# A change to a kernel

A Trainium2 kernel in raw Bass. Each change is traced through the code before it is run; then its result is given, and at the end why.

## The inputs

From the reference program:

~~~python
kernel_name = 'mk_gnn_resnorm_d4_gnn_r8_800c17'
~~~

The reference program's inputs, by name, type and shape:

~~~text
x: float32 [6250, 64]
src: int32 [206250]
dst: int32 [206250]
edge_attr_64: float32 [206250, 64]
edge_type_8: int32 [206250]
L0_gnn_w1: float32 [64, 64]
L0_gnn_b1: float32 [64]
L0_gnn_w2: float32 [64, 64]
L0_gnn_b2: float32 [64]
L1_gnn_fc_weight: float32 [8, 64, 64]
L1_gnn_attn_weight: float32 [8, 128, 1]
L2_gnn_eps: float32 [1]
L2_gnn_W1: float32 [64, 128]
L2_gnn_b1: float32 [128]
L2_gnn_W2: float32 [128, 64]
L2_gnn_b2: float32 [64]
L3_gnn_W_node: float32 [64, 64]
L3_gnn_W_edge: float32 [64, 64]
L3_gnn_attn_query: float32 [4, 16]
L3_gnn_attn_key: float32 [4, 16]
L3_gnn_attn_edge: float32 [4, 16]
L3_gnn_bias: float32 [64]
~~~

## The kernel

This version passes the check below. Parts that the changes do not touch are left out, as marked.

~~~python
from contextlib import ExitStack
import itertools
import concourse.bass as bass
from concourse import mybir
F32 = mybir.dt.float32
BF16 = mybir.dt.bfloat16
I32 = mybir.dt.int32
ALU = mybir.AluOpType
ACT = mybir.ActivationFunctionType
AX = mybir.AxisListType.X
PE_ONLY = (mybir.EngineType.PE,)
P = 128
N = 6250
NB = -(-N // P)
NLAST = N - (NB - 1) * P
E = 206250
T = -(-E // P)
# ... lines 18 to 23 stand in the diff
BODY = CH * SLOTS
ITERS = V // BODY
RING = 16
DEPTH = 32
QUAD = 4
EARLY = 2
HCH = 26
HSLOTS = 2
HITERS = T // (HCH * HSLOTS)
EQ = 125
PIECES = ITERS - 1
EC = E // (EQ * PIECES)
UNIT = 3
UNITS = EC // (2 * UNIT)
D = 64
R = 8
H = 4
HD = D // H
AW = 68
BANK = 512
BPB = BANK // AW
NG = NB // BPB
W1ROW = D + 1
W3ROW = H * (HD + 1) + H
# ... lines 48 to 54 stand in the diff
    def on(self, ins, k=1):
        ins.then_inc(self.sem, k)
        self.n += k
        return self.n
class Before:
    def __init__(self, sync, pool, vector):
# ... lines 61 to 65 left out
def fresh(nc, ctx):
    def sb(name, shape, dt=F32):
        return ctx.enter_context(nc.sbuf_tensor(name, shape, dt))
    def ps(name, shape, dt=F32):
        return ctx.enter_context(nc.psum_tensor(name, shape, dt))
    return sb, ps
def linked(engine, count):
    def link(ins):
        engine.wait_ge(count.sem, count.on(ins))
    return link
def along(ap, n):
    return ap.unsqueeze(2).broadcast_to([ap.shape[0], ap.shape[1], n])
def node_rows(table):
    return table.rearrange("(b p) f -> p b f", p=P)
def build(nc, x, src, dst, edge_attr, etype, w0a, b0a, w0b, b0b, fc, attn, eps2, w2a, b2a, w2b, b2b,
          wn, we, aq, ak, ae, bias3, out):
    with ExitStack() as whole:
        sb, _ = fresh(nc, whole)
        live = []
        def sem(name):
            live.append(nc.alloc_semaphore(name=name))
            return live[-1]
# ... lines 88 to 97 left out
        iota = sb("iota", [P, P])
# ... lines 99 to 116 left out
        xcur = sb("xcur", [P, NB, D])
        agg = sb("agg", [P, NB, AW])
        table0 = dram("table0", (NB * P, D))
        table1 = dram("table1", (NB * P * R, W1ROW))
        table2 = dram("table2", (NB * P, D))
# ... lines 122 to 126 left out
        spread1 = dram("spread1", (VP + 1, R))
        spread3 = dram("spread3", (VP + 1, H))
        nodes1 = dram("nodes1", (NB * P, R))
        nodes3 = dram("nodes3", (NB * P, H))
        target_d = dram("target_d", (H, VP))
        we_d = dram("we_d", (EP * H,))
# ... lines 133 to 151 left out
            after = tsb("after", [P, G, P])
# ... lines 153 to 195 left out
            hot_ready = sem("hot_ready")
# ... lines 197 to 293 left out
                        def body(i, first):
                            for s in range(HSLOTS):
                                c = i * HSLOTS + s
                                if not first:
                                    dve.wait_ge(counted, c - HSLOTS + 1)
                                for hot, part, n in ((lo_hot, lo16, P), (hi_hot, hi16, NB)):
                                    nc.vector.tensor_tensor(
                                        hot[:, s], iota_h[:, 0:n],
                                        part[:, bass.ds(c * HCH, HCH)].unsqueeze(1).broadcast_to([P, n, HCH]),
                                        ALU.is_equal).then_inc(hot_ready, 1)
# ... lines 304 to 401 left out
                        def body(i):
                            for s in range(HSLOTS):
                                pe.wait_ge(hot_ready, 2 * (i * HSLOTS + s + 1))
                                for k in range(HCH):
                                    last = nc.tensor.matmul(deg_ps[:], lo_hot[:, s, :, k], hi_hot[:, s, :, k], start=False, stop=True,
                                                            skip_group_check=True)
                                last.then_inc(counted, 1)
# ... lines 409 to 449 left out
        TOP = (NG - 1) * BANK + (BPB - 1) * AW
# ... lines 451 to 457 left out
        def keep_sums(dve, acc, summed, kept, width):
            dve.wait_ge(summed, 1 + V // QUAD)
            for b in range(NG):
                nc.vector.tensor_copy(agg[:, b * BPB:(b + 1) * BPB, 0:width],
                                      acc[:, b * BANK:b * BANK + BPB * AW].rearrange("p (b f) -> p b f", f=AW)[:, :, 0:width])\
                    .then_inc(kept, 1)
            dve.wait_ge(kept, NG)
        def edge_scores(tsb, tps):
# ... lines 466 to 468 left out
            W = UNIT * P
            C = UNIT * 2 * H
            feat = tsb("feat", [P, EC * D])
            feat_t = tsb("feat_t", [P, W])
            part = tsb("part", [P, UNITS * C])
# ... lines 474 to 477 left out
            turn = tps("turn", [P, BANK])
# ... lines 479 to 544 left out
            def tensor(pe, i, n):
# ... lines 546 to 553 left out
                for pair in range(u * UNIT, (u + 1) * UNIT):
                    last = nc.tensor.transpose(turn[:, (pair - u * UNIT) * P:(pair - u * UNIT + 1) * P], feat[:, pair * 2 * D:(pair + 1) * 2 * D], ident[:])
# ... lines 556 to 568 left out
        def gather_sum(tag, table, beside=None):
            with ExitStack() as st:
                tsb, tps = fresh(nc, st)
                more = beside(tsb, tps) if beside else None
                rows = tsb(f"rows_{tag}", [P, SLOTS, CH, D + 1])
                idx_c = tsb(f"idx_c_{tag}", [P, SLOTS, CH], I32)
                neg_c = tsb(f"neg_c_{tag}", [P, SLOTS, CH])
                hot = tsb(f"hot_{tag}", [P, DEPTH, P])
                dist = tsb(f"dist_{tag}", [P, 2, QUAD, P], BF16)
                acc = tps(f"acc_{tag}", [P, NG * BANK])
                chunk_ready = sem(f"chunk_ready_{tag}")
                gathered = [sem(f"gathered_{tag}_{s}") for s in range(SLOTS)]
                dist_ready = sem(f"dist_ready_{tag}")
                hot_ready = sem(f"hot_ready_{tag}")
                summed = sem(f"summed_{tag}")
                kept = sem(f"kept_{tag}")
                one = sem(f"one_{tag}")
                with nc.Block() as block:
                    @block.scalar
                    def _(act):
# ... lines 589 to 594 left out
                        def hots(i, s, first):
                            act.wait_ge(chunk_ready, 2 * (i * SLOTS + s + 1))
                            for k in range(0, CH, QUAD):
                                n = s * CH + k
                                if not (first and n < DEPTH):
                                    act.wait_ge(summed, 1 + i * (BODY // QUAD) + (n - DEPTH) // QUAD + 1)
                                one_hots(act, neg_c[:, s, k:k + QUAD], dist, hot, n % DEPTH, dist_ready, i * (BODY // QUAD) + n // QUAD, hot_ready)
                        AHEAD = SLOTS - 1
                        def body(i, first, second):
                            for s in range(SLOTS):
                                columns(i, s, first)
                                if s >= AHEAD:
                                    hots(i, s - AHEAD, first)
                                elif not first:
                                    hots(i - 1, s - AHEAD + SLOTS, second)
# ... lines 610 to 616 left out
                    def _(pool):
                        def body(i, first):
                            for s in range(SLOTS):
                                want = held(pool, 2 * (i * SLOTS + s + 1))
                                pool.wait_ge(one, 1)
                                pool.wait_ge(chunk_ready, want)
                                for k in range(CH):
                                    pool.indirect_dma_start(rows[:, s, k, 0:D], None, table,
                                                            bass.IndirectOffsetOnAxis(idx_c[:, s, k:k + 1], 0)).then_inc(gathered[s], 16)
                        steps(pool, body)
                    @block.vector
                    def _(dve):
                        nc.vector.memset(rows[:, :, :, D:D + 1], 1.0).then_inc(one, 1)
                        if more:
                            more.vector_first(dve)
                            with dve.Fori(1, ITERS) as i:
                                more.vector(dve, i)
                            more.vector_last(dve)
                        keep_sums(dve, acc, summed, kept, D + 1)
                    @block.tensor
                    def _(pe):
                        zero_sums(acc, summed)
                        pe.wait_ge(one, 1)
                        def body(i, first):
                            for s in range(SLOTS):
                                _, at = nc.values_load_multi_w_load_instructions(
                                    offs[0:1, bass.ds((i * SLOTS + s) * CH, CH)], engines=PE_ONLY, min_val=0, max_val=TOP)
                                pe.wait_ge(gathered[s], 16 * CH * (i + 1))
                                for k in range(CH):
                                    n = s * CH + k
                                    if more and not first:
                                        more.tensor(pe, i, n)
                                    if k % QUAD == 0:
                                        pe.wait_ge(hot_ready, i * (BODY // QUAD) + n // QUAD + 1)
                                    ins = add_visit(acc, at[k], hot[:, n % DEPTH], rows[:, s, k, :])
                                    if k % QUAD == QUAD - 1:
                                        ins.then_inc(summed, 1)
                        steps(pe, body)
                        if more:
# ... lines 656 to 665 stand in the diff
                idx_c = tsb(f"idx_c_{tag}", [P, 2, P], I32)
                neg_c = tsb(f"neg_c_{tag}", [P, 2, P])
                hot = tsb(f"hot_{tag}", [P, RING, P])
                dist = tsb(f"dist_{tag}", [P, 2, QUAD, P], BF16)
                msg = tsb(f"msg_{tag}", [P, 2, PIECE, sums])
                score = tsb(f"score_{tag}", [P, heads, P])
# ... lines 672 to 680 left out
                rise = tsb(f"rise_{tag}", [P, heads + 1])
                scale = tsb(f"scale_{tag}", [P, heads + 1])
                acc = tps(f"acc_{tag}", [P, NG * BANK])
                work = tps(f"work_{tag}", [P, BANK])
                if edge_scores is not None:
                    tile_c = tsb(f"tile_c_{tag}", [P, 2, 1], I32)
# ... lines 687 to 697 stand in the diff
                before_ready = sem(f"before_ready_{tag}")
                before_done = sem(f"before_done_{tag}")
                rise_ready = sem(f"rise_ready_{tag}")
                rise_spread = sem(f"rise_spread_{tag}")
                rise_done = sem(f"rise_done_{tag}")
                diff_ready = sem(f"diff_ready_{tag}")
                exp_ready = sem(f"exp_ready_{tag}")
                factor_ready = sem(f"factor_ready_{tag}")
                prob_done = sem(f"prob_done_{tag}")
                scaled = sem(f"scaled_{tag}")
                msg_ready = sem(f"msg_ready_{tag}")
                dist_ready = sem(f"dist_ready_{tag}")
                hot_ready = sem(f"hot_ready_{tag}")
# ... lines 711 to 725 stand in the diff
                        def columns(g, u):
                            nc.scalar.copy(idx_c[:, u], idx_tl[:, bass.ds(g * P, P)]).then_inc(chunk_ready, 1)
                            nc.scalar.copy(neg_c[:, u], neg_tl[:, bass.ds(g * P, P)]).then_inc(chunk_ready, 1)
                            if edge_scores is not None:
                                nc.scalar.copy(tile_c[:, u], tile_of[:, bass.ds(g, 1)]).then_inc(chunk_ready, 1)
                        def exps(g, first):
                            act.wait_ge(diff_ready, g + 1)
                            nc.scalar.activation(score[:], score[:], ACT.Exp).then_inc(exp_ready, 1)
# ... lines 734 to 768 stand in the diff
                            pool.wait_ge(chunk_ready, want)
                            if edge_scores is not None:
                                pool.indirect_dma_start(edge_c[:, u], None, edge_scores.rearrange("(t x) -> t x", x=P * heads),
                                                        bass.IndirectOffsetOnAxis(tile_c[:, u], 0)).then_inc(edge_in[u], 16)
                            for k in range(q0, q1):
                                pool.indirect_dma_start(rows[:, u, k, 0:row], None, table,
# ... lines 775 to 792 stand in the diff
                                ins.then_inc(chain_sem, 1)
                                dve.wait_ge(chain_sem, turn * LINKS + done[0])
                            def way(n, mneg, goes, what, into, flip, end):
                                v = (lambda a: a[:, ::-1]) if flip else (lambda a: a)
                                m = mneg[:, bass.ds(g, 1), :].rearrange("p o c -> p (o c)")
                                go = goes[0:heads, bass.ds(g, 1), P - q1 if flip else q0:P - q0 if flip else q1].rearrange("p o c -> p (o c)")
                                for h in range(heads):
                                    link(nc.vector.tensor_tensor_scan(v(local[:, h]), m, v(what[:, h]), LOW, ALU.add, ALU.max))
                                nc.vector.tensor_copy(tail[:], local[:, :, end]).then_inc(tails_ready, 1)
                                dve.wait_ge(tails_done, 2 * turn + n + 1)
                                link(nc.vector.tensor_copy(tails[:], work[0:heads, 0:P]))
                                start = LOW if flip or first else so_far[:, 0:1]
                                link(nc.vector.tensor_tensor_scan(v(state[:, q0:q1]), go, v(tails[:, q0:q1]), start, ALU.add, ALU.max))
                                if flip:
                                    link(nc.vector.memset(before[:, q1 - 1:q1], LOW))
                                    nc.vector.tensor_copy(before[:, q0:q1 - 1], state[:, q0 + 1:q1]).then_inc(before_ready, 1)
                                else:
# ... lines 810 to 814 left out
                                    nc.vector.tensor_copy(before[:, q0 + 1:q1], state[:, q0:q1 - 1]).then_inc(before_ready, 1)
                                dve.wait_ge(before_done, 2 * turn + n + 1)
# ... lines 817 to 819 left out
                            dve.wait_ge(scores_done, turn + 1)
                            link(nc.vector.tensor_tensor(score[:], work[:, 0:heads * P].rearrange("p (h c) -> p h c", h=heads),
                                                         target[:, :, bass.ds(g * P, P)], ALU.add))
                            if edge_scores is not None:
                                dve.wait_ge(edge_in[u], 16 * (uses + 1))
# ... lines 825 to 828 left out
                            nc.vector.tensor_tensor(score[:], score[:], best_b[:], ALU.subtract).then_inc(diff_ready, 1)
                            if not first:
# ... lines 831 to 833 left out
                                nc.vector.tensor_copy(rise[f, heads:heads + 1], rel_first[f, bass.ds(g, 1)]).then_inc(rise_ready, 1)
                                dve.wait_ge(rise_spread, turn)
# ... lines 836 to 839 left out
                                dve.wait_ge(factor_ready, turn)
                                dve.wait_ge(summed, 1 + P // QUAD * g + q0 // QUAD)
                                at = dve.value_load(offs[0:1, bass.ds(g * P + q0, 1)], min_val=0, max_val=TOP)
                                for h in range(heads):
                                    here = acc[:, bass.ds(at + h * part, part)]
                                    nc.vector.tensor_scalar(here, here, scale[:, h:h + 1], None, ALU.mult).then_inc(scaled, 1)
                            if first:
                                for _ in range(LINKS - done[0]):
                                    link(nc.vector.memset(tail[:], 0.0))
                            assert done[0] == LINKS
                            dve.wait_ge(prob_done, turn + 1)
                            prob = work[:, 0:heads * P].rearrange("p (h c) -> p h c", h=heads)
                            for k in range(q0, q1, PIECE):
                                m = k // PIECE % 2
                                if not (first and k < 2 * PIECE):
                                    dve.wait_ge(summed, 1 + g * (P // QUAD) + (k - PIECE) // QUAD)
                                nc.vector.tensor_tensor(
                                    msg[:, m].rearrange("p k (h d) -> p k h d", h=heads),
# ... lines 858 to 872 stand in the diff
                        pe.wait_ge(one, 1)
                        def offsets(g, lo):
                            return nc.values_load_multi_w_load_instructions(
                                offs[0:1, bass.ds(g * P + lo, CH)], engines=PE_ONLY, min_val=0, max_val=TOP)[1]
                        def body(g, u, uses, first, turn=None, q0=0, q1=P):
# ... lines 878 to 884 stand in the diff
                                last = nc.tensor.transpose(work[0:q1, h * P:(h + 1) * P], rows[:, u, 0:q1, score_at + h], ident[:])
                            last.then_inc(scores_done, 1)
                            for n in range(2):
                                want = held(pe, 2 * turn + n + 1)
                                pe.wait_ge(one, 1)
                                pe.wait_ge(tails_ready, want)
# ... lines 891 to 894 left out
                            if not first:
                                want = held(pe, turn)
                                pe.wait_ge(one, 1)
                                pe.wait_ge(rise_ready, want)
                                nc.tensor.matmul(work[:, 0:heads + 1], ones[q0:q0 + 1, :], rise[q0:q0 + 1, :], start=True, stop=True).then_inc(rise_spread, 1)
                                want = held(pe, turn)
                                pe.wait_ge(one, 1)
                                pe.wait_ge(rise_done, want)
                            pe.wait_ge(exp_ready, turn + 1)
                            for h in range(heads):
                                last = nc.tensor.transpose(work[:, h * P:(h + 1) * P], score[:, h], ident[:])
                            last.then_inc(prob_done, 1)
                            if not first:
                                pe.wait_ge(scaled, heads * turn)
# ... lines 909 to 915 stand in the diff
                                    if k % QUAD == QUAD - 1:
                                        ins.then_inc(summed, 1)
                        groups(pe, body)
        def normalise(tag, y, tmp, small, result_out=None):
            chain = Count(sem(f"norm_chain_{tag}"))
            var_ready = sem(f"var_ready_{tag}")
            std_ready = sem(f"std_ready_{tag}")
            x_ready = sem(f"x_ready_{tag}")
            x_out = sem(f"x_out_{tag}")
            mean, var, std, rstd = (small[:, n] for n in range(4))
            with nc.Block() as block:
                @block.vector
                def _(dve):
                    link = linked(dve, chain)
                    link(nc.vector.reduce_sum(mean, y[:], AX))
                    link(nc.vector.tensor_scalar(mean, mean, 1.0 / D, None, ALU.mult))
                    link(nc.vector.tensor_tensor(y[:], y[:], along(mean, D), ALU.subtract))
                    link(nc.vector.tensor_tensor(tmp[:], y[:], y[:], ALU.mult))
                    link(nc.vector.reduce_sum(var, tmp[:], AX))
                    nc.vector.tensor_scalar(var, var, 1.0 / D, EPS, ALU.mult, ALU.add).then_inc(var_ready, 1)
                    dve.wait_ge(std_ready, 1)
                    link(nc.vector.reciprocal(rstd, std))
                    nc.vector.tensor_tensor(xcur[:], y[:], along(rstd, D), ALU.mult).then_inc(x_ready, 1)
                @block.scalar
                def _(act):
                    act.wait_ge(var_ready, 1)
                    nc.scalar.sqrt(std, var).then_inc(std_ready, 1)
                @block.sync
                def _(sp):
                    if result_out is not None:
                        sp.wait_ge(x_ready, 1)
                        n = result_out(sp, x_out)
                        sp.wait_ge(x_out, n)
        def node_layer(tag, w_in, b_in, w_out, b_out, hidden, func, inputs, cols, split, nodes, edges, emit, make_weights):
            with ExitStack() as st:
# ... lines 951 to 960 left out
                square = tsb(f"square_{tag}", [P, BPB, D])
                xg = tsb(f"xg_{tag}", [P, BPB, D])
                x_t = tsb(f"x_t_{tag}", [D, BPB * P])
                small = tsb(f"small_{tag}", [P, 4, BPB])
                mean, var, std, rstd = (small[:, n] for n in range(4))
# ... lines 966 to 981 left out
                var_ready = sem(f"var_ready_{tag}")
                std_ready = sem(f"std_ready_{tag}")
                x_ready = sem(f"x_ready_{tag}")
# ... lines 985 to 991 left out
                S = len(split)
                PRODUCTS = BPB * S
                def groups(engine, body):
                    body(0, True, False)
                    with engine.Fori(1, NG - 1) as g:
                        body(g, False, False)
                    body(NG - 1, False, True)
                with nc.Block() as block:
                    @block.sync
                    def _(sp):
                        sp.dma_start(wa[:], w_in).then_inc(loaded, 16)
                        sp.dma_start(ba[:], b_in.unsqueeze(1)).then_inc(loaded, 16)
                        sp.dma_start(wb[:], w_out).then_inc(loaded, 16)
                        sp.dma_start(bb[:], b_out.partition_broadcast(P)).then_inc(loaded, 16)
                        make_weights["load"](sp, proj_in)
                        def body(g, first, last):
                            for b in range(BPB):
                                sp.wait_ge(z_kept, g * PRODUCTS + (b + 1) * S)
                                emit["store"](sp, stage, g * BPB + b, b).then_inc(staged, 16)
                        groups(sp, body)
                        sp.dma_start(node_rows(nodes), node[:]).then_inc(nodes_out, 16)
                        sp.wait_ge(staged, 16 * NB)
                        sp.wait_ge(nodes_out, 16)
                    @block.gpsimd
                    def _(pool):
                        for b in range(NB):
                            k = P if b < NB - 1 else NLAST
                            pool.wait_ge(z_kept, (b + 1) * S)
                            pool.indirect_dma_start(edges, bass.IndirectOffsetOnAxis(runstart[0:k, b:b + 1], 0), node[0:k, b, :], None)\
                                .then_inc(scattered, 16)
                        pool.wait_ge(scattered, 16 * NB)
# ... lines 1023 to 1030 left out
                            def link(ins):
                                done[0] += 1
                                ins.then_inc(chain_sem, 1)
                                dve.wait_ge(chain_sem, g * LINKS + done[0])
# ... lines 1035 to 1070 left out
                        def body(g, first, last):
                            act.wait_ge(g_done, g + 1)
                            nc.scalar.activation(g_t[:], g_ps[:, 0:BPB * P], func, bias=ba[:, 0:1]).then_inc(gt_ready, 1)
                            if not first:
                                keep(g - 1, EARLY, second(g))
                            act.wait_ge(var_ready, g + 1)
                            nc.scalar.sqrt(std, var).then_inc(std_ready, 1)
                            if not first:
                                keep(g - 1, LATE, second(g))
# ... lines 1080 to 1145 left out
        def target_rows(tag, cols, heads, nodes, edges, target, parts, by_relation):
            def make(tsb, tps, spare):
                W = V // parts
# ... lines 1149 to 1180 left out
                def vector(dve):
                    link = linked(dve, chain)
                    dve.wait_ge(first_in, 16)
                    for k in range(parts):
# ... lines 1185 to 1187 left out
                        for r in range(cols):
                            spread = starts[:, :, r] if by_relation else part[:, r]
                            link(nc.vector.tensor_tensor_scan(spread, inside[:, k * W:(k + 1) * W], starts[:, :, r], first[:, r:r + 1], ALU.mult, ALU.add))
                            last = nc.vector.tensor_copy(first[:, r:r + 1], spread[:, W - 1:W])
                            if by_relation or r < cols - 1:
                                link(last)
                        if by_relation:
                            link(nc.vector.scalar_tensor_tensor(part[:, 0], et_s[:], 0.0, starts[:, :, 0], ALU.is_equal, ALU.mult))
                            for r in range(1, R):
                                link(nc.vector.scalar_tensor_tensor(pick, et_s[:], float(r), starts[:, :, r], ALU.is_equal, ALU.mult))
                                last = nc.vector.tensor_tensor(part[:, 0], part[:, 0], pick, ALU.add)
# ... lines 1199 to 1205 left out
        with ExitStack() as st:
# ... lines 1207 to 1217 left out
            chain = Count(sem("runstart_chain"))
# ... lines 1219 to 1236 left out
                def _(act):
                    act.wait_ge(deg_ready, 1)
                    nc.scalar.sqrt(root[:], deg[:]).then_inc(root_ready, 1)
                @block.tensor
                def _(pe):
                    pe.wait_ge(counts_ready, 1)
                    nc.tensor.matmul(count_ps[:, 0, 0:NB], below[:], total[:], start=True, stop=True)
                    nc.tensor.matmul(count_ps[:, 1, 0:NB], ones[:], total[:], start=True, stop=True).then_inc(counts_done, 1)
        recycle()
        with ExitStack() as layer:
            lsb, _ = fresh(nc, layer)
            node1 = lsb("node1", [P, NB, R])
            HALF = R // 2 * W1ROW
            def w1_load(sp, loaded):
                sp.dma_start(fc_s[:], fc.rearrange("r i o -> i r o")).then_inc(loaded, 16)
                sp.dma_start(attn_s[:], attn.rearrange("r k o -> (r k o)").partition_broadcast(D)).then_inc(loaded, 16)
            def w1_compute(dve, link, loaded, tsb, wsum):
                dve.wait_ge(loaded, 32)
                at = attn_s[:].rearrange("p (r k) -> p r k", r=R)
# ... lines 1256 to 1269 left out
            def mean_sum(h, g):
                return nc.vector.tensor_tensor(h[:], agg[:, bass.ds(g * BPB, BPB), 0:D],
                                               in_scale[:, bass.ds(g * BPB, BPB)].unsqueeze(2).broadcast_to([P, BPB, D]), ALU.mult)
            with ExitStack() as st:
                tsb, _ = fresh(nc, st)
                fc_s = tsb("fc_s", [D, R, D])
                attn_s = tsb("attn_s", [D, R * 2 * D])
                prod = tsb("prod1", [D, R, D])
                score_w = tsb("score_w", [D, 2, R])
                table1_v = table1.rearrange("(b p r) f -> b p (r f)", p=P, r=R)
                node_layer("l0", w0a, b0a, w0b, b0b, D, ACT.Gelu, mean_sum,
                        2 * HALF + R, ((0, HALF + R), (HALF + R, 2 * HALF + R)), nodes1, spread1,
                        dict(buffers=lambda tsb: (tsb("stage1", [P, BPB, 2 * HALF]), node1),
                             ones=lambda link, stage: None,
                             keep=keep1,
# ... lines 1285 to 1316 stand in the diff
            tsb, tps = fresh(nc, st)
            eps_in = sem("eps_in")
            eps_done = Count(sem("eps_done"))
            with nc.Block() as block:
                @block.sync
                def _(sp):
                    sp.dma_start(eps_s[:], eps2.partition_broadcast(P)).then_inc(eps_in, 16)
                @block.vector
                def _(dve):
                    dve.wait_ge(eps_in, 16)
                    linked(dve, eps_done)(nc.vector.tensor_scalar(eps_s[:], eps_s[:], 1.0, None, ALU.add))
        recycle()
        with ExitStack() as layer:
            lsb, _ = fresh(nc, layer)
            node3 = lsb("node3", [P, NB, H])
            KEY = H * (HD + 1)
            def w3_load(sp, loaded):
                sp.dma_start(wn_s[:], wn).then_inc(loaded, 16)
                for n, a in enumerate((ak, aq)):
                    sp.dma_start(att_s[:, n], a.rearrange("h d -> (h d)").partition_broadcast(P)).then_inc(loaded, 16)
            def w3_compute(dve, link, loaded, tsb, wsum):
# ... lines 1338 to 1340 left out
                for n in range(2):
                    link(nc.vector.tensor_tensor(prod3[0:D], wn_s[:], att_s[0:D, n], ALU.mult))
                    last = nc.vector.reduce_sum(wsum[:, KEY + n * H:KEY + (n + 1) * H], prod3[0:D].rearrange("p (h d) -> p h d", h=H), AX)
# ... lines 1344 to 1351 left out
            def own_and_sum(h, g):
                return nc.vector.scalar_tensor_tensor(h[:], xcur[:, bass.ds(g * BPB, BPB), :], eps_s[:, 0:1],
                                                      agg[:, bass.ds(g * BPB, BPB), 0:D], ALU.mult, ALU.add)
            with ExitStack() as st:
                tsb, _ = fresh(nc, st)
# ... lines 1357 to 1359 left out
                table3_v = table3.rearrange("(b p) f -> b p f", p=P)
                node_layer("l2", w2a, b2a, w2b, b2b, w2a.shape[1], ACT.Relu, own_and_sum,
                        KEY + 2 * H, ((0, KEY + 2 * H),), nodes3, spread3,
                        dict(buffers=lambda tsb: (tsb("stage3", [P, BPB, W3ROW]), node3),
                             ones=lambda link, stage: link(nc.vector.memset(stage[:], 1.0)),
                             keep=keep3,
# ... lines 1366 to 1400 stand in the diff
def kernel(**inputs):
    import numpy as np
    import concourse.bacc as bacc
    from concourse.bass_utils import run_bass_kernel_spmd
    nc = bacc.Bacc("TRN2", target_bir_lowering=False, num_devices=1)
# ... lines 1406 to 1410 left out
    args.append(nc.dram_tensor("out", (N, D), F32, kind="ExternalOutput").ap())
    build(nc, *args)
    return run_bass_kernel_spmd(nc, [arrays], core_ids=[0]).results[0]["out"]
~~~

## The check

Each version is built for the chip and then run in the instruction-level simulator with its race detector on. The run must end, and the outputs must be finite and agree with the reference within bounds. A version can fail by a data race, a semaphore race, a deadlock, NaN or inf, wrong values, a read of memory that it has not written, or a refusal by the build. The simulator fills memory that was never written with NaN and refuses most reads of bytes that still belong to an earlier tile. The race detector takes semaphore waits and drains, with what follows from them, as order. Queue order serves between TensorE's matmuls and transposes, except in the row-tile case below; on another engine it does not order a compute instruction's write after an earlier compute instruction's read, whatever the distance. It also counts as data races, when nothing orders them, two engines on one PSUM bank and 32-partition quadrant, reads included; two matmuls from different row tiles of one tiling mode into one bank and quadrant; and two Pool instructions in which different Q7 cores both read or both write the same 16 partitions, the cores being counted from each operand's start partition. A wait on an engine's compute instruction covers its earlier compute instructions. Most reads of SBUF or PSUM bytes last written under another tensor's name are refused, padding included.

## Change 1, to the kernel above

~~~diff
--- before.py
+++ after.py
@@ -18,6 +18,7 @@
 EP = T * P
 G = -(-(T + NB - 1) // P)
 V = G * P
+VU = T + NB - 1
 VP = V * P
 CH = 16
 SLOTS = 4
@@ -48,7 +49,7 @@
 HALVES = (0, NB // 2), (NB // 2, NB)
 EPS = 1e-5
 LOW = -3.0e38
-assert E == EQ * PIECES * UNITS * UNIT * 2 and V == BODY * ITERS and T == HCH * HSLOTS * HITERS and NB == BPB * NG
+assert E == EQ * PIECES * UNITS * UNIT * 2 and V == BODY * ITERS and VU % QUAD == 0 and V - VU < QUAD * 2 and T == HCH * HSLOTS * HITERS and NB == BPB * NG
 class Count:
     def __init__(self, sem):
         self.sem, self.n = sem, 0
@@ -656,10 +657,11 @@
                             more.tensor_last(pe)
                     if more:
                         block.sync(more.sync)
-        def attend(tag, table, idx_tl, row, width, score_at, heads, target, curve, before_first, edge_scores=None):
+        def attend(tag, table, idx_tl, row, width, score_at, heads, target, curve, before_first, result_out, own_row=None, edge_scores=None):
             sums = width if heads == 1 else heads * (HD + 1)
             part = sums // heads
             PIECE = 16
+            LAST = (0, P // 2), (P // 2, 3 * P // 4), (3 * P // 4, VU - (G - 1) * P)
             with ExitStack() as st:
                 tsb, tps = fresh(nc, st)
                 rows = tsb(f"rows_{tag}", [P, 2, P, width])
@@ -687,11 +689,14 @@
                     edge_c = tsb(f"edge_c_{tag}", [P, 2, P * heads])
                     edge_in = [sem(f"edge_in_{tag}_{s}") for s in range(2)]
                 COLUMNS = 2 if edge_scores is None else 3
+                if own_row is not None:
+                    own_s = msg[:].rearrange("p m k f -> p (m k f)")[:, -D:]
+                    own_in = sem(f"own_in_{tag}")
                 first_part = before_first(tsb, tps, msg[:].rearrange("p m k f -> p (m k f)"))
                 chain_sem = sem(f"chain_{tag}")
                 chunk_ready = sem(f"chunk_ready_{tag}")
                 gathered = [sem(f"gathered_{tag}_{s}") for s in range(2)]
-                gathered_last = sem(f"gathered_last_{tag}")
+                gathered_last = {q0: sem(f"gathered_last_{tag}_{q0}") for q0, _ in LAST[1:]}
                 scores_done = sem(f"scores_done_{tag}")
                 tails_ready = sem(f"tails_ready_{tag}")
                 tails_done = sem(f"tails_done_{tag}")
@@ -711,15 +716,28 @@
                 summed = sem(f"summed_{tag}")
                 kept = sem(f"kept_{tag}")
                 one = sem(f"one_{tag}")
-                HALF = P // 2
+                spare = rows[:].rearrange("p u k f -> p (u k f)")
+                y = spare[:, 0:NB * D].rearrange("p (b f) -> p b f", f=D)
+                square = spare[:, NB * D:2 * NB * D].rearrange("p (b f) -> p b f", f=D)
+                count = spare[:, 2 * NB * D:2 * NB * D + heads * NB].rearrange("p (h b) -> p h b", h=heads)
+                small = spare[:, 2 * NB * D + heads * NB:2 * NB * D + (heads + 4) * NB].rearrange("p (n b) -> p n b", n=4)
+                mean, var, std, rstd = (small[:, n] for n in range(4))
+                PARTS = (0, NG // 2 + 1), (NG // 2 + 1, NG)
+                centred = sem(f"centred_{tag}")
+                squared = sem(f"squared_{tag}")
+                var_ready = sem(f"var_ready_{tag}")
+                std_ready = sem(f"std_ready_{tag}")
+                x_ready = sem(f"x_ready_{tag}")
+                x_out = sem(f"x_out_{tag}")
+                end_chain = Count(sem(f"end_chain_{tag}"))
                 def groups(engine, body):
                     body(0, 0, 0, True)
                     with engine.Fori(0, G // 2 - 1) as j:
                         body(1 + 2 * j, 1, j, False)
                         body(2 + 2 * j, 0, j + 1, False)
                     body(G - 2, 1, G // 2 - 1, False)
-                    body(G - 1, 0, G // 2, False, G - 1, 0, HALF)
-                    body(G - 1, 0, G // 2, False, G, HALF, P)
+                    for n, (q0, q1) in enumerate(LAST):
+                        body(G - 1, 0, G // 2, False, G - 1 + n, q0, q1)
                 with nc.Block() as block:
                     @block.scalar
                     def _(act):
@@ -734,35 +752,38 @@
                             if not first:
                                 act.wait_ge(rise_done, g)
                                 nc.scalar.activation(scale[:, 0:heads], scale[:, 0:heads], ACT.Exp).then_inc(factor_ready, 1)
-                        def body(g, u, uses, first, last_group=False):
+                        def body(g, u, uses, first, turn=None, q0=0, q1=P):
                             if first:
                                 columns(0, 0)
                                 columns(1, 1)
-                            else:
+                            elif turn is None:
                                 act.wait_ge(summed, 1 + P // QUAD * g)
                                 columns(g + 1, 1 - u)
-                            exps(g, first)
-                            if not (isinstance(g, int) and g >= G - 2):
-                                hots(g, u, first)
-                        def hots(g, u, first):
-                            for k in range(0, P, QUAD):
+                            act.wait_ge(chunk_ready, COLUMNS * (g + 1))
+                            hots(g, u, first, q0, q0 + RING)
+                            exps(g if turn is None else turn, first)
+                            hots(g, u, first, q0 + RING, q1)
+                        def hots(g, u, first, q0, q1):
+                            for k in range(q0, q1, QUAD):
                                 if not (first and k < RING):
                                     act.wait_ge(summed, 1 + g * (P // QUAD) + (k - RING) // QUAD + 1)
                                 one_hots(act, neg_c[:, u, k:k + QUAD], dist, hot, k % RING, dist_ready, g * (P // QUAD) + k // QUAD, hot_ready)
-                        body(0, 0, 0, True)
-                        with act.Fori(0, G // 2 - 1) as j:
-                            body(1 + 2 * j, 1, j, False)
-                            body(2 + 2 * j, 0, j + 1, False)
-                        body(G - 2, 1, G // 2 - 1, False)
-                        exps(G - 1, False)
-                        exps(G, False)
+                        groups(act, body)
+                        for n in range(len(PARTS)):
+                            act.wait_ge(centred, n + 1)
+                            b0, b1 = (b * BPB for b in PARTS[n])
+                            nc.scalar.activation(square[:, b0:b1], y[:, b0:b1], ACT.Square).then_inc(squared, 1)
+                        for n in range(len(PARTS)):
+                            act.wait_ge(var_ready, n + 1)
+                            b0, b1 = (b * BPB for b in PARTS[n])
+                            nc.scalar.sqrt(std[:, b0:b1], var[:, b0:b1]).then_inc(std_ready, 1)
                     @block.gpsimd
                     def _(pool):
                         def body(g, u, uses, first, turn=None, q0=0, q1=P):
                             if q0 > 0:
                                 for k in range(q0, q1):
                                     pool.indirect_dma_start(rows[:, u, k, 0:row], None, table,
-                                                            bass.IndirectOffsetOnAxis(idx_c[:, u, k:k + 1], 0)).then_inc(gathered_last, 16)
+                                                            bass.IndirectOffsetOnAxis(idx_c[:, u, k:k + 1], 0)).then_inc(gathered_last[q0], 16)
                                 return
                             want = held(pool, COLUMNS * (g + 1))
                             pool.wait_ge(one, 1)
@@ -775,18 +796,30 @@
                                                         bass.IndirectOffsetOnAxis(idx_c[:, u, k:k + 1], 0)).then_inc(gathered[u], 16)
                         first_part.pool(pool)
                         groups(pool, body)
-                    block.sync(first_part.sync)
+                    @block.sync
+                    def _(sp):
+                        if own_row is not None:
+                            sp.dma_start(own_s, own_row.partition_broadcast(P)).then_inc(own_in, 16)
+                        first_part.sync(sp)
+                        for n in range(len(PARTS)):
+                            sp.wait_ge(x_ready, n + 1)
+                            done = result_out(sp, PARTS[n][0] * BPB, PARTS[n][1] * BPB, x_out)
+                        sp.wait_ge(x_out, done)
                     @block.vector
                     def _(dve):
                         if width > row:
                             nc.vector.memset(rows[:, :, :, row:width], 1.0).then_inc(one, 1)
                         else:
                             nc.vector.memset(tail[:], 0.0).then_inc(one, 1)
+                        if own_row is not None:
+                            dve.wait_ge(own_in, 16)
+                            nc.vector.scalar_tensor_tensor(xcur[:], xcur[:], 2.0, own_s.unsqueeze(1).broadcast_to([P, NB, D]), ALU.mult, ALU.add)\
+                                .then_inc(end_chain.sem, 1)
+                            end_chain.n += 1
                         first_part.vector(dve)
                         LINKS = 13 + COLUMNS + 4 * heads
                         def body(g, u, uses, first, turn=None, q0=0, q1=P):
                             done = [0]
-                            late = isinstance(g, int) and g >= G - 2
                             turn = g if turn is None else turn
                             def link(ins):
                                 done[0] += 1
@@ -858,15 +891,40 @@
                                     rows[:, u, k:k + PIECE, 0:sums].rearrange("p k (h d) -> p k h d", h=heads),
                                     prob[:, :, k:k + PIECE].rearrange("p h k -> p k h").unsqueeze(3).broadcast_to([P, PIECE, heads, part]),
                                     ALU.mult).then_inc(msg_ready, 1)
-                                if late:
-                                    for n in range(k, k + PIECE):
-                                        if n % QUAD == 0:
-                                            dve.wait_ge(summed, 1 + g * (P // QUAD) + (n - RING) // QUAD + 1)
-                                        ins = nc.vector.tensor_scalar(hot[:, n % RING], iota[:], neg_c[:, u, n:n + 1], 0.0, ALU.add, ALU.is_equal)
-                                        if n % QUAD == QUAD - 1:
-                                            ins.then_inc(hot_ready, 1)
                         groups(dve, body)
-                        keep_sums(dve, acc, summed, kept, sums)
+                        link = linked(dve, end_chain)
+                        dve.wait_ge(summed, 1 + VU // QUAD)
+                        sums_of = acc[:].rearrange("p (n x) -> p n x", x=BANK)[:, :, 0:BPB * AW].rearrange("p n (b f) -> p n b f", f=AW)
+                        for h in range(heads):
+                            last = nc.vector.tensor_scalar(count[:, h].rearrange("p (n b) -> p n b", b=BPB), sums_of[:, :, :, h * part + part - 1],
+                                                           1.0e-30, None, ALU.max)
+                            end_chain.on(last)
+                        dve.wait_ge(end_chain.sem, end_chain.n)
+                        link(nc.vector.reciprocal(count, count))
+                        for n, (n0, n1) in enumerate(PARTS):
+                            b = slice(n0 * BPB, n1 * BPB)
+                            for k in range(n0, n1):
+                                kb = slice(k * BPB, (k + 1) * BPB)
+                                last = nc.vector.tensor_tensor(
+                                    y[:, kb].rearrange("p b (h d) -> p b h d", h=heads),
+                                    sums_of[:, k, :, 0:sums].rearrange("p b (h d) -> p b h d", h=heads)[:, :, :, 0:D // heads],
+                                    count[:, :, kb].rearrange("p h b -> p b h").unsqueeze(3).broadcast_to([P, BPB, heads, D // heads]), ALU.mult)
+                                end_chain.on(last)
+                            dve.wait_ge(end_chain.sem, end_chain.n)
+                            link(nc.vector.tensor_tensor(y[:, b], y[:, b], xcur[:, b], ALU.add))
+                            link(nc.vector.reduce_sum(mean[:, b], y[:, b], AX))
+                            link(nc.vector.tensor_scalar(mean[:, b], mean[:, b], 1.0 / D, None, ALU.mult))
+                            nc.vector.tensor_tensor(y[:, b], y[:, b], along(mean[:, b], D), ALU.subtract).then_inc(centred, 1)
+                        for n, (n0, n1) in enumerate(PARTS):
+                            b = slice(n0 * BPB, n1 * BPB)
+                            dve.wait_ge(squared, n + 1)
+                            link(nc.vector.reduce_sum(var[:, b], square[:, b], AX))
+                            nc.vector.tensor_scalar(var[:, b], var[:, b], 1.0 / D, EPS, ALU.mult, ALU.add).then_inc(var_ready, 1)
+                        for n, (n0, n1) in enumerate(PARTS):
+                            b = slice(n0 * BPB, n1 * BPB)
+                            dve.wait_ge(std_ready, n + 1)
+                            link(nc.vector.reciprocal(rstd[:, b], std[:, b]))
+                            nc.vector.tensor_tensor(xcur[:, b], y[:, b], along(rstd[:, b], D), ALU.mult).then_inc(x_ready, 1)
                     @block.tensor
                     def _(pe):
                         zero_sums(acc, summed)
@@ -878,7 +936,7 @@
                             turn = g if turn is None else turn
                             places = {lo: offsets(g, lo) for lo in range(q0, q0 + EARLY * CH, CH)}
                             if q0 > 0:
-                                pe.wait_ge(gathered_last, 16 * (q1 - q0))
+                                pe.wait_ge(gathered_last[q0], 16 * (q1 - q0))
                             else:
                                 pe.wait_ge(gathered[u], 16 * P * uses + 16 * q1)
                             for h in range(heads):
@@ -909,7 +967,7 @@
                             for lo in range(q0, q1, CH):
                                 at = places[lo] if lo in places else offsets(g, lo)
                                 pe.wait_ge(msg_ready, g * (P // PIECE) + lo // PIECE + 1)
-                                for k in range(lo, lo + CH):
+                                for k in range(lo, min(lo + CH, q1)):
                                     if k % QUAD == 0:
                                         pe.wait_ge(hot_ready, g * (P // QUAD) + k // QUAD + 1)
                                     ins = add_visit(acc, at[k - lo], hot[:, k % RING], msg[:, (k // PIECE) % 2, k % PIECE, :])
@@ -1285,32 +1343,13 @@
                              store=lambda sp, stage, block, b: sp.dma_start(
                                  table1_v[bass.ds(block, 1)].rearrange("o p f -> (o p) f"), stage[:, b])),
                         dict(load=w1_load, compute=w1_compute))
+            def store_table2(sp, b0, b1, done):
+                sp.dma_start(node_rows(table2)[:, b0:b1], xcur[:, b0:b1]).then_inc(done, 16)
+                return 32
             target = lsb("target1", [P, 1, V])
             attend("a1", table1, idx1_tl, W1ROW, W1ROW + 1, D, 1, target,
                    lambda s: nc.vector.tensor_scalar(s, s, 0.0, None, ALU.max),
-                   target_rows("l1", R, 1, nodes1, spread1, target, 2, True))
-        def attention_mean(tag, y, count, at, heads, width):
-            chain = Count(sem(f"mean_chain_{tag}"))
-            with nc.Block() as block:
-                @block.vector
-                def _(dve):
-                    link = linked(dve, chain)
-                    link(nc.vector.tensor_scalar(count, at(agg), 1.0e-30, None, ALU.max))
-                    link(nc.vector.reciprocal(count, count))
-                    a4 = agg[:, :, 0:heads * width].rearrange("p b (h d) -> p b h d", h=heads)[:, :, :, 0:D // heads]
-                    for h in range(heads):
-                        link(nc.vector.tensor_tensor(y[:, :, h * (D // heads):(h + 1) * (D // heads)], a4[:, :, h],
-                                                     along(count[:, h], D // heads), ALU.mult))
-                    link(nc.vector.tensor_tensor(y[:], y[:], xcur[:], ALU.add))
-        with ExitStack() as st:
-            tsb, _ = fresh(nc, st)
-            y = tsb("y1", [P, NB, D])
-            tmp = tsb("tmp1", [P, NB, D])
-            small = tsb("small1", [P, 4, NB])
-            count = tsb("count1", [P, 1, NB])
-            attention_mean("l1", y, count[:], lambda a: a[:, :, D + 1].unsqueeze(1), 1, W1ROW + 1)
-            normalise("l1", y, tmp, small,
-                      lambda sp, done: (sp.dma_start(node_rows(table2), xcur[:]).then_inc(done, 16), 16)[1])
+                   target_rows("l1", R, 1, nodes1, spread1, target, 2, True), store_table2)
         recycle()
         gather_sum("l2", table2)
         with ExitStack() as st:
@@ -1366,35 +1405,16 @@
                              store=lambda sp, stage, block, b: sp.dma_start(
                                  table3_v[bass.ds(block, 1)].rearrange("o p f -> (o p) f"), stage[:, b])),
                         dict(load=w3_load, compute=w3_compute))
+            def store_out(sp, b0, b1, done):
+                whole = min(b1, NB - 1)
+                sp.dma_start(out[b0 * P:whole * P, :].rearrange("(b p) f -> p b f", p=P), xcur[:, b0:whole, :]).then_inc(done, 16)
+                if b1 == NB:
+                    sp.dma_start(out[whole * P:N, :], xcur[0:NLAST, whole, :]).then_inc(done, 16)
+                return 48
             target = lsb("target3", [P, H, V])
             attend("a3", table3, src_tl, W3ROW, W3ROW, KEY, H, target,
                    lambda s: nc.vector.scalar_tensor_tensor(s, s, 0.01, s, ALU.mult, ALU.max),
-                   target_rows("l3", H, H, nodes3, spread3, target, 13, False), we_d)
-        with ExitStack() as st:
-            tsb, _ = fresh(nc, st)
-            y = tsb("y3", [P, NB, D])
-            tmp = tsb("tmp3", [P, NB, D])
-            small = tsb("small3", [P, 4, NB])
-            count = tsb("count3", [P, H, NB])
-            bias_s = tsb("bias_s", [P, D])
-            bias_in = sem("bias_in")
-            chain = Count(sem("bias_chain"))
-            attention_mean("l3", y, count[:], lambda a: a[:, :, 0:KEY].rearrange("p b (h d) -> p h b d", h=H)[:, :, :, HD], H, HD + 1)
-            with nc.Block() as block:
-                @block.sync
-                def _(sp):
-                    sp.dma_start(bias_s[:], bias3.partition_broadcast(P)).then_inc(bias_in, 16)
-                @block.vector
-                def _(dve):
-                    link = linked(dve, chain)
-                    link(nc.vector.tensor_tensor(y[:], y[:], xcur[:], ALU.add))
-                    dve.wait_ge(bias_in, 16)
-                    link(nc.vector.tensor_tensor(y[:], y[:], bias_s[:].unsqueeze(1).broadcast_to([P, NB, D]), ALU.add))
-            def store(sp, done):
-                sp.dma_start(out[0:(NB - 1) * P, :].rearrange("(b p) f -> p b f", p=P), xcur[:, 0:NB - 1, :]).then_inc(done, 16)
-                sp.dma_start(out[(NB - 1) * P:N, :], xcur[0:NLAST, NB - 1, :]).then_inc(done, 16)
-                return 32
-            normalise("l3", y, tmp, small, store)
+                   target_rows("l3", H, H, nodes3, spread3, target, 13, False), store_out, bias3, we_d)
 _INS = ["x", "src", "dst", "edge_attr_64", "edge_type_8", "L0_gnn_w1", "L0_gnn_b1", "L0_gnn_w2", "L0_gnn_b2",
         "L1_gnn_fc_weight", "L1_gnn_attn_weight", "L2_gnn_eps", "L2_gnn_W1", "L2_gnn_b1", "L2_gnn_W2", "L2_gnn_b2",
         "L3_gnn_W_node", "L3_gnn_W_edge", "L3_gnn_attn_query", "L3_gnn_attn_key", "L3_gnn_attn_edge", "L3_gnn_bias"]
~~~

### Trace

1. Hunks in diff order.
 - Constants: `VU = T + NB - 1` and a longer assert.
 - `attend` signature, with `LAST` as three parts of the last group.
 - `own_s`, a view of `msg`'s tail, with `own_in`; `gathered_last` becomes one semaphore per part.
 - `spare` views of `rows` (`y`, `square`, `count`, `small`), the end semaphores, `groups` with three last turns.
 - ACT: one-hots for every group, the first RING before `exps`; then Square and sqrt.
 - Pool: `gathered_last[q0]`.
 - SP: bias load and output stores.
 - DVE: `xcur` pre-scaled; late one-hots and `keep_sums` dropped; the count and the attention mean read `acc` directly, and the normalisation follows on `y`.
 - PE: waits and `min(lo + CH, q1)`.
 - Callers: `attention_mean` and `normalise` calls removed, `store_table2` and `store_out` added.

2. Constants. T = 1612, NB = 49, G = ceil(1660/128) = 13, V = 1664, VU = 1660, NG = 7, BPB = 7. VU % 4 = 0 and V - VU = 4 < 8, so the assert holds. `LAST` = (0,64), (64,96), (96,124). At most T + NB - 1 = 1660 visits exist, so the four dropped columns carry nothing.

3. Turns. Groups 0, 1..10, 11, then turns 12, 13, 14 on g = 12. DVE uses `turn * LINKS + done[0]`, PE uses `turn + 1` and `2 * turn + n + 1`, and ACT passes `turn` to `exps`. All three engines run the same 15 turns.

4. Does ACT deadlock, now that `hots(g, u, first, q0, q0 + RING)` precedes `exps`? For g = 5, k = 0 waits `summed` >= 1+160-4+1 = 158, and k = 12 waits 161. `act.wait_ge(summed, 1 + P // QUAD * g)` has already waited 161. At turn 13, k = 64 waits 1+384+12+1 = 398 and k = 76 waits 401, which is the end of part 0; part 0's hots 16..63 were issued after `exps(12)`. At turn 14, k = 96..108 needs at most 409, the end of part 1. Later k needs only visits whose hots are already issued. At g = 0 the first sixteen need nothing and k = 16 waits 2. No cycle appears.

5. Is `neg_c` ready for the earlier hots? `act.wait_ge(chunk_ready, COLUMNS * (g + 1))` covers `columns(g)`. `columns(12, 0)` comes from body 11, since its `turn` is None; g = 12 issues none. The overwrite of `neg_c[1-u]` follows all visits of group g-1, hence its `hot_ready`, hence those reads on ACT. The body of `one_hots` is left out, but its index `g*32 + k//4` runs 0..414 unbroken.

6. Last counts. `hot_ready` ends at 384+31 = 415, and k = 120 waits 384+30+1 = 415. `summed` ends at 1+415, which equals `1 + VU // QUAD`. `msg_ready` for lo = 112 waits 96+8 = 104, and DVE's k = 96 and 112 give 103 and 104. `range(112, 124)` ends on k = 123, with 123 % 4 = 3, so the increment occurs.

7. `gathered_last[64]` takes 32 DMAs, 512, and PE waits 16*32. `gathered_last[96]` takes 28, 448, and PE waits 448. Each semaphore has one full wait, so no wait can be met by another part's DMAs, as a single shared semaphore would have allowed.

8. Stale data: DVE's piece k = 112 reads `rows[:, 0, 112:128]`, and columns 124..127 were not gathered in group 12. They hold group 10's rows, finite and under the same name; the products land in `msg` slots 12..15 that PE does not visit. `work[124:128]` is likewise stale at turn 14, left by earlier full transposes. The scan's `ALU.max` makes `local` at least `score`, so an exponent of score minus a maximum that includes it does not overflow; the combining lines 825 to 828 are left out. Part 0 already leaves rows above 64 stale in this way.

9. Backward slice for part 3: `P - q1 : P - q0` = 4:32, 28 entries, against `v(state[:, 96:124])`, 28 entries. Reversed column 123 is index 4. It agrees. The `so_far` lines are left out; the printed pieces are written in q0 and q1.

10. `ones[q0:q0 + 1, :]` and `rise[q0:q0 + 1, :]` at q0 = 96: K = 1 at row start 96. The Trainium skill's TensorE page gives operand starts 0/32/64/96 as tile positions, so a 32-row tile there is legal; whether the builder adds a narrower rule is not shown. Row tiles into one `work` bank: PE waits `rise_ready` before and `rise_done` after, and DVE waits `rise_spread`, so no other row tile is in flight. DVE's single-partition slice starts at 96, a quadrant boundary.

11. Is `spare` free when written? Size: 2*3136 + 8*49 = 6664 floats against 2*128*66 = 16896. DVE waits `summed` 416; the final visits waited `msg_ready` 104, so DVE's own reads of `rows` are done, which queue order alone would not give. PE transposes precede, and every gather was waited by PE through `gathered[u]` or `gathered_last`. All views are of `rows`, so no foreign name is read. `y`, `square`, `count` and `small` are disjoint.

12. New PSUM reads: `sums_of` is [P,7,7,68] over seven banks; PE has finished, and ACT reads `y` and `var`, not PSUM. Each `tensor_tensor` has one PSUM input and one SBUF input, so the PSUM page's single-PSUM-input rule is kept. Count column: a1 h*66+65, where `rows` is set to 1.0; a3 h*17+16, HD of each head. Output views match: [P,7,heads,D//heads].

13. DVE chain: `end_chain.on(last)` seven or fewer times, then a wait on `end_chain.n`; in a3 n starts at 1 from the pre-scale. Each dependent step is linked. `y` after the subtract is read by DVE only after `squared`, which ACT sets after `centred`. `var_ready` and `std_ready` close the sqrt. `xcur` is overwritten after its linked read.

14. Algebra of a3: old y = mean + xcur + xcur + bias; new mean + (2*xcur + bias). It is equal. a1 adds `xcur` once, as before.

15. `own_s`: the last 64 floats of `msg`, loaded by SP and awaited through `own_in`. Later `msg` writes follow many DVE waits on DVE increments, so the read is covered. `first_part` also receives `msg` as scratch; which bytes it takes is in left-out lines 1149 to 1180. With 13 parts W = 128 and `msg` holds 2176 floats, so an overlap cannot be shown from the page.

16. Stores: a1 has 2 DMAs, total 32. a3: part 0 blocks 0..27, one DMA; part 1 blocks 28..47 plus block 48 with 106 rows; total 48. `x_ready` n + 1 guards each, and later `xcur` writes are in other blocks. Removing `keep_sums` leaves `kept` merely unused; the next `agg` reader follows the l2 gather, which still fills it.

17. Weighing: every count, range and reuse printed closes. The riskiest new access is the reuse of `rows` as `y` and `count`, closed by `dve.wait_ge(summed, 1 + VU // QUAD)`. Remaining doubts are the row start 96 in the builder and the unseen scratch layout beside `own_s`; neither is a fault on the printed lines. The forecast is a pass.

Verdict before the run: it passes the check (chance of passing: 73 in 100).

### Result

The version passed the check. It also gave the right result on a Trainium2 chip.

## Why change 1 passed

A near version failed with a data race:

~~~text
RaceCondition: Single-core race (core 0)
READ(neg_c_a1) without proper synchronization with prior op WRITE(neg_c_a1) which is Activation instruction #2466, but this READ is only synchronized with Activation instructions through #2464.
Prior Instruction I-5412 : ACT TensorCopy out=[dt.float32@neg_c_a1_set:[[256, 128], [1, 128]]] in=[dt.float32@neg_tl_set:[[1664, 128], [1, 128]]]  update:S[chunk_ready_a1]++1
Current Instruction I-5415 : ACT Activation out=[dt.bfloat16@dist_a1_set:[[1024, 128], [1, 128]]] in=[dt.float32@iota_set:[[128, 128], [1, 128]], dt.float32@neg_c_a1_set:[[256, 128], [1, 1]], 1, 0] func=ActivationFunctionType.Abs  update:S[dist_ready_a1]++1
~~~

From that version to this one:

~~~diff
--- before.py
+++ after.py
@@ -760,4 +760,5 @@
                                 act.wait_ge(summed, 1 + P // QUAD * g)
                                 columns(g + 1, 1 - u)
+                            act.wait_ge(chunk_ready, COLUMNS * (g + 1))
                             hots(g, u, first, q0, q0 + RING)
                             exps(g if turn is None else turn, first)
~~~

The easiest place to break was the ACT body. The old kernel called `exps(g, first)` before `hots`, and `act.wait_ge(diff_ready, g + 1)` there led back through DVE's `scores_done` wait and PE's `gathered` wait to Pool's `pool.wait_ge(chunk_ready, want)`, so the copy into `neg_c` was covered. The change moves the first RING one-hots ahead of `exps`, straight after `columns`, which loses that cover.

Without the new wait, the near version reported I-5415, an ACT Abs that reads `neg_c_a1`, against I-5412, the ACT copy that writes it: Activation instruction #2466, while the read was ordered only through #2464. Queue order on ACT does not order a read after a write; the message shows this.

The added `act.wait_ge(chunk_ready, COLUMNS * (g + 1))` supplies the order. At g = 0 in a1, COLUMNS is 2 and the wait is for 2, which the idx and neg copies of `columns(0, 0)` supply. For later groups the copies were issued by the preceding body. All three parts of the last group wait for the same total, issued in the body of G - 2.

The late reuse of `rows` is closed by `dve.wait_ge(summed, 1 + VU // QUAD)`.

The trace in hindsight. The forecast was right. Step 5 decided it: it asked whether `neg_c` is ready for the earlier hots and closed it with the `chunk_ready` wait, the very line whose absence failed. It did not say that ACT queue order alone would fall short, and step 17 ranked the reuse of `rows` as riskier. Steps 5, 8, 9 and 15 leaned partly on left-out lines. The pass settles the doubts about the row start at 96 and the scratch beside `own_s` for this build and check; the chip run also gave the right result.

To carry over. When work on an engine is moved ahead of a wait, check whether that wait also ordered, through other engines, the engine's own earlier writes that the moved work reads; if so, and no earlier wait still covers those writes, a wait that covers them or an explicit drain is needed.
